# A change to a kernel

A Trainium2 kernel in raw Bass. Each change is traced through the code before it is run; then its result is given, and at the end why.

## The inputs

From the reference program:

~~~python
kernel_name = 'mk_adj_seq_d1_adj_r2_26f61b'
~~~

The reference program's inputs, by name, type and shape:

~~~text
x: float32 [4096, 256]
adj: int32 [4096, 4096]
L0_gnn_Wq: float32 [256, 256]
L0_gnn_bq: float32 [256]
L0_gnn_Wk: float32 [256, 256]
L0_gnn_bk: float32 [256]
L0_gnn_Wv: float32 [256, 256]
L0_gnn_bv: float32 [256]
L0_gnn_Wo: float32 [256, 256]
L0_gnn_bo: float32 [256]
L0_gnn_W1: float32 [1024, 256]
L0_gnn_b1: float32 [1024]
L0_gnn_W2: float32 [256, 1024]
L0_gnn_b2: float32 [256]
L0_gnn_ln1_g: float32 [256]
L0_gnn_ln1_b: float32 [256]
L0_gnn_ln2_g: float32 [256]
L0_gnn_ln2_b: float32 [256]
~~~

## The kernel

This version passes the check below. Parts that the changes do not touch are left out, as marked.

~~~python
from contextlib import ExitStack
import concourse.bass as bass
from concourse import mybir
# ... lines 4 to 10 stand in the diff
P = 128
N = 4096
D = 256
HEADS = 8
DK = D // HEADS
FF = 1024
EPS = 1e-5
TILES = N // P
GROUP = 4
GROUPS = TILES // GROUP
KC = D // P
FC = FF // P
SCALE = 1.0 / float(DK) ** 0.5
NEG = -1.0e9
MISSING = -1.0e30
BANK = 512
BANKS = 8
FOUND = 8
EDGES = [[0, 27, 94, 203, 353, 543, 774, 1047, 1360, 1713, 2108, 2544, 3020, 3537, N],
         [0, 448, 1792, N], [0, 448, 1792, N], [0, 1024, N]] + [[0, 1024, N]] * 4 + [[0, N]] * (TILES - 8)
ROOM = [16] + [8] * (TILES - 1)
CHUNKS = [1] + [2] * 7 + [3] * 8 + [3, 2, 2, 2] * 4
NSEG = [len(e) - 1 for e in EDGES]
NCH = [NSEG[t] * CHUNKS[t] for t in range(TILES)]
# ... lines 35 to 45 stand in the diff
class At:
    def __init__(self, g, j, g0):
        self.g = g + j // GROUP if j >= GROUP else g
        self.j = j % GROUP
        self.g0 = g0 + j // GROUP
        self.rep = GROUP * self.g0 + self.j
        self.par = self.rep % 2
# ... lines 53 to 66 left out
    def next(self):
        return At(self.g, self.j + 1, self.g0)
def build(nc, x, xT, adj, wqkvT, bq, bk, bqkv, woT, bo, w1T, b1, w2T, b2, g1, be1, g2, be2, out):
    with ExitStack() as ctx:
        def sb(name, shape, dt=F32):
            return ctx.enter_context(nc.sbuf_tensor(name, shape, dt))
        def sem(name):
            return ctx.enter_context(nc.semaphore(name))
        def flat(ap):
            return ap.rearrange("p a b -> p (a b)")
        ps = ctx.enter_context(nc.psum_tensor("ps", [P, BANKS, BANK], F32))
        QE, SMALL, ELL, POST, ME, ACC = 0, 2, 3, 4, 6, 7
        wqkv = sb("wqkv", [P, KC, 3 * D])
        wo = sb("wo", [P, KC, D])
        w1 = sb("w1", [P, KC, FF])
        w2 = sb("w2", [P, FC, D])
        bias_qkv = sb("bias_qkv", [P, 3 * D])
# ... lines 84 to 86 left out
        rows = {n: sb("row_" + n, [P, D]) for n in ("bo", "b2", "g1", "be1", "g2", "be2")}
        ident = sb("ident", [P, P])
        not_ident = sb("not_ident", [P, P])
        before = sb("before", [P, P])
# ... lines 91 to 99 left out
        q_all = sb("q_all", [P, TILES, D])
        kv_dram = nc.dram_tensor("kv_table", (N, 2 * D), F32, kind="Internal").ap()
        kv_self = [sb(f"kv_self{i}", [P, 2 * D]) for i in range(2)]
# ... lines 103 to 113 left out
        MOST = [max(NCH[i::2]) for i in range(2)]
# ... lines 115 to 117 left out
        spread = sb("spread", [P, REST * FOUND * HEADS])
        slot_hot = [sb(f"slot_hot{i}", [P, MOST[i] * (16 if i == 0 else 8)]) for i in range(2)]
        slot_of = [sb(f"slot_of{i}", [P, MOST[i]]) for i in range(2)]
# ... lines 121 to 134 stand in the diff
        recip = sb("recip", [P, HEADS])
        flag = sb("flag", [P, 1], I32)
        flag_f = sb("flag_f", [P, 1])
# ... lines 138 to 145 stand in the diff
        s_kv_out = [sem("s_kv_out0"), sem("s_kv_out1")]
        adj_loaded = [sem("adj_loaded0"), sem("adj_loaded1")]
        diag_clear = sem("diag_clear")
# ... lines 149 to 166 left out
        product_ready = sem("product_ready")
# ... lines 168 to 175 left out
        top_all_ready = sem("top_all_ready")
        me_ps = sem("me_ps")
        below_ready = sem("below_ready")
        probs_ready = sem("probs_ready")
        weighted = sem("weighted")
        acc_ps = sem("acc_ps")
# ... lines 182 to 196 left out
        post = {"g": GROUP, **views, **post_signals("p_")}
        ff_flat = flat(post_buffers["ffT"][:])
        xbuf = ff_flat[:, 0:2 * KC * GROUP * P].rearrange("p (b k n) -> p b k n", b=2, k=KC)
        words = NCH[0] * ROOM[0] * HEADS
        spread_of = [ff_flat[:, 0:words], spread[:]]
        rt_of = [ff_flat[:, words:words + NCH[0] * P].rearrange("p (c n) -> p c n", n=P), rt[0][:], rt[1][:]]
        lots = words + NCH[0] * P
        picked_of = [ff_flat[:, lots:lots + NCH[0] * ROOM[0]], picked[:]]
        absent_of = [ff_flat[:, lots + NCH[0] * ROOM[0]:lots + 2 * NCH[0] * ROOM[0]], absent[:]]
# ... lines 206 to 217 stand in the diff
        gstat = sb("gstat", [P, 4])
        gpost = {"g": 1, **{n: (v[:, 0:1] if n in ("ctx", "x", "h1", "stats", "mv", "rstd") else v) for n, v in views.items()},
                 **post_signals("g_")}
        gpost["ctxT"] = post_buffers["ctxT"][:, :, 0:P]
        gpost["ffT"] = post_buffers["ffT"][:, :, 0:P]
        (s_gx, s_gkt_ps, s_gkt, s_gadj, s_gmask, s_gdiag, s_gxq, s_gqt_ps, s_gqt, s_gscores, s_gmasked, s_gmax, s_gnm,
# ... lines 224 to 230 stand in the diff
        x_rows = x.rearrange("(t p) d -> p t d", p=P)
        out_rows = out.rearrange("(t p) d -> p t d", p=P)
        xT_cols = xT.rearrange("(k p) n -> p k n", p=P)
        def wait(eng, s, value):
            if not isinstance(value, int) or value > 0:
                eng.wait_ge(s, value)
        def unit_range(q):
            return q.total(U_AT)
        def per_unit(table, q, u):
            at = unit_range(q) + u
            return table[:, bass.ds(at, 1)] if not isinstance(at, int) else table[:, at:at + 1]
        def lists(q, u):
            if q.rep == 0:
# ... lines 244 to 249 stand in the diff
            a = adj_buf[q.par]
            cols = EDGES[q.rep]
            dve.wait_ge(adj_loaded[q.par], (q.g * 2 + q.j // 2 + 1) * 16)
            diag = a[:, bass.ds(q.t * P, P)] if not isinstance(q.t, int) else a[:, q.t * P:(q.t + 1) * P]
            wait(dve, extracted, q.t)
            nc.vector.tensor_tensor(diag, diag, not_ident[:], ALU.mult).then_inc(diag_clear, 1)
# ... lines 256 to 284 left out
        def count_act(act, q):
            act.wait_ge(diag_clear, q.t + 1)
            wait(act, counted, q.t)
            for u in range(q.nseg):
                lo, hi = EDGES[q.rep][u], EDGES[q.rep][u + 1]
                last = nc.scalar.activation(counted_out[:, lo:hi], adj_buf[q.par][:, lo:hi], ACT.Copy,
                                            accum_out=per_unit(counts, q, u))
            last.then_inc(counted, 1)
# ... lines 293 to 337 left out
        def distance_act(act, q):
            wait(act, me_ps, q.t - 1)
            if q.rep == 0:
                act.wait_ge(s_qkv_ps, TILES)
            act.wait_ge(starts_ready, q.g + 1)
            for u in range(q.nseg):
                w = q.per * P
                last = nc.scalar.activation(flat(rt_of[buf(q)])[:, u * w:(u + 1) * w], edge_no[:, 0:w], ACT.Abs,
                                            bias=per_unit(neg_mid, q, u))
            last.then_inc(distance, 1)
        def rt_dve(dve, q):
            dve.wait_ge(distance, q.t + 1)
            for u in range(q.nseg):
                w = q.per * P
                part = flat(rt_of[buf(q)])[:, u * w:(u + 1) * w]
                last = nc.vector.tensor_scalar(part, part, per_unit(half, q, u), None, ALU.is_le)
            last.then_inc(rt_ready, 1)
        def lists_pe(pe, q, prefixes):
            pe.wait_ge(rt_ready, q.t + 1)
            pe.wait_ge(starts_ready, prefixes)
            wait(pe, onehot_ready, q.t)
            w = q.room + 2
            for c in range(q.nch):
                last = nc.tensor.matmul(ps[:, SMALL, c * w:(c + 1) * w], rt_of[buf(q)][:, c, :], lists(q, c // q.per),
                                        start=True, stop=True)
            last.then_inc(lists_ps, 1)
        def hot(q):
            return slot_hot[q.par][:, 0:q.nch * q.room].rearrange("p (c k) -> p c k", k=q.room)
        def cols_dve(dve, q):
# ... lines 367 to 370 left out
            nc.vector.tensor_tensor(slots.rearrange("p (u c) -> p u c", c=q.per),
                                    edge_col[:, 0:q.per].unsqueeze(1).to_broadcast([P, q.nseg, q.per]),
                                    at[:, :, q.room].rearrange("p (u c) -> p u c", c=q.per), ALU.subtract).then_inc(slots_ready, 1)
            nc.vector.tensor_copy(row_of[q.par][:, 0:q.nch], at[:, :, q.room + 1])
            dve.wait_ge(slots_ready, q.t + 1)
            nc.vector.tensor_tensor(hot(q), slot_no[:, 0:q.room].unsqueeze(1).to_broadcast([P, q.nch, q.room]),
                                    slots.unsqueeze(2).to_broadcast([P, q.nch, q.room]), ALU.is_equal).then_inc(hot_ready, 1)
            dve.wait_ge(hot_ready, q.t + 1)
            wait(dve, cols_ready, q.t)
# ... lines 380 to 398 stand in the diff
            wait(act, acc_ps, q.t - 1)
            rows_at = bass.ds(q.t * P, P) if not isinstance(q.t, int) else slice(q.t * P, (q.t + 1) * P)
            act.dma_start(kv_self[q.par][:], kv_dram[rows_at, :]).then_inc(self_loaded[q.par], 16)
        def q_tile(q):
            return q_all[:, bass.ds(q.t, 1), :] if not isinstance(q.t, int) else q_all[:, q.t:q.t + 1, :]
        def fills(q):
# ... lines 405 to 411 stand in the diff
                    last = nc.tensor.matmul(ps[:, bank, c * D:(c + 1) * D], rt_of[buf(q)][:, c0 + c, :], flat(q_tile(q)),
                                            start=True, stop=True)
                last.then_inc(qe_ps, 1)
        def scores_dve(dve, q):
            dve.wait_ge(gathered[q.par], (q.total(G_AT) + q.nch) * 16)
            for bank, c0, n, place, number in fills(q):
# ... lines 418 to 442 stand in the diff
            pe.wait_ge(onehot_ready, q.t + 1)
            w = q.room * HEADS
            for u in range(q.nseg):
                for c in range(q.per):
                    k = u * q.per + c
                    bank, off = ELL + u * w // BANK, u * w % BANK
                    last = nc.tensor.matmul(ps[:, bank, off:off + w], onehot_of[buf(q)][:, k, :],
                                            spread_of[1 if q.rep else 0][:, k * w:(k + 1) * w], start=(c == 0), stop=(c == q.per - 1))
            last.then_inc(ell_ps, 1)
        def top_dve(dve, q):
            wait(dve, ell_masked, q.t)
            for u in range(q.nseg):
                last = nc.vector.tensor_scalar(absent_of[1 if q.rep else 0][:, u * q.room:(u + 1) * q.room], slot_no[:, 0:q.room], per_unit(counts, q, u), MISSING,
                                               ALU.is_ge, ALU.mult)
            last.then_inc(absent_ready, 1)
            dve.wait_ge(absent_ready, q.t + 1)
            dve.wait_ge(ell_ps, q.t + 1)
            k = q.nseg * q.room
            masked = spread_of[1 if q.rep else 0][:, 0:k * HEADS]
            src = flat(ps[:, ELL:ELL + (k * HEADS + BANK - 1) // BANK, :])[:, 0:k * HEADS]
            nc.vector.tensor_tensor(masked.rearrange("p (k h) -> p k h", h=HEADS), src.rearrange("p (k h) -> p k h", h=HEADS),
                                    absent_of[1 if q.rep else 0][:, 0:k].unsqueeze(2).to_broadcast([P, k, HEADS]), ALU.add).then_inc(ell_masked, 1)
# ... lines 465 to 488 stand in the diff
            last.then_inc(weighted, 1)
        def sum_pe(pe, q):
            pe.wait_ge(weighted, q.t + 1)
# ... lines 492 to 498 stand in the diff
            wait(dve, ctx_ready, q.t)
            nc.vector.reciprocal(recip[:], ps[:, ACC, 0:HEADS]).then_inc(recip_ready, 1)
            dve.wait_ge(recip_ready, q.t + 1)
            if q.j == 0:
                wait(dve, post["ctxT_ps"], q.g)
            nc.vector.tensor_tensor(post["ctx"][:, q.j, :].rearrange("p (h d) -> p h d", d=DK),
                                    ps[:, ACC, HEADS:HEADS + D].rearrange("p (h d) -> p h d", d=DK),
                                    recip[:].unsqueeze(2).to_broadcast([P, HEADS, DK]), ALU.mult).then_inc(ctx_ready, 1)
# ... lines 507 to 509 left out
        def post_store(sp, q, n, t):
            sp.wait_ge(q["final"], n + 1)
# ... lines 512 to 519 left out
        def post_pe_ctx(pe, q, n, bank, ctx_sem, ctx_value):
            pe.wait_ge(ctx_sem, ctx_value)
            wait(pe, q["res2"], n)
            transposed(pe, q["ctx"], q["g"], bank, q["ctxT_ps"])
        def post_pe_attn(pe, q, n, bank):
            pe.wait_ge(q["ctxT_done"], n + 1)
# ... lines 526 to 530 left out
        def post_pe_h1(pe, q, n, bank):
            pe.wait_ge(q["h1_done"], n + 1)
            transposed(pe, q["h1"], q["g"], bank, q["h1T_ps"])
        def post_pe_ff(pe, q, n, bank, fs):
            for f in fs:
                if f == 0:
                    pe.wait_ge(q["h1T"], n + 1)
                if f >= 2:
                    pe.wait_ge(q["ff"], n * FC + f - 1)
                for k in range(KC):
                    last = nc.tensor.matmul(ps[:, bank + f % 2, 0:q["g"] * P], w1[:, k, f * P:(f + 1) * P], q["ctxT"][:, k, :],
                                            start=(k == 0), stop=(k == KC - 1))
                last.then_inc(q["ff_ps"], 1)
        def post_pe_out(pe, q, n, bank, js):
            for j in js:
                if j == 0:
                    pe.wait_ge(q["ff"], (n + 1) * FC)
                for f in range(FC):
                    last = nc.tensor.matmul(ps[:, bank + j * D // BANK, j * D % BANK:j * D % BANK + D],
                                            q["ffT"][:, f, j * P:(j + 1) * P], w2[:, f, :], start=(f == 0), stop=(f == FC - 1))
                if j == q["g"] - 1:
                    last.then_inc(q["out_ps"], 1)
        def post_act_copy(act, q, n, bank, ready, done):
            w = KC * q["g"] * P
            act.wait_ge(q[ready], n + 1)
            src = flat(ps[:, bank:bank + (w + BANK - 1) // BANK, :])[:, 0:w]
            nc.scalar.copy(q["ctxT"], src.rearrange("p (k n) -> p k n", k=KC)).then_inc(q[done], 1)
        def post_act_ff(act, q, n, bank, fs):
            for f in fs:
                act.wait_ge(q["ff_ps"], n * FC + f + 1)
                nc.scalar.activation(q["ffT"][:, f, :], ps[:, bank + f % 2, 0:q["g"] * P], ACT.Relu,
                                     bias=bias_1T[:, f:f + 1]).then_inc(q["ff"], 1)
        def post_dve_sum(dve, q, n, bank, k):
            g = q["g"]
            w = g * D
            src = flat(ps[:, bank:bank + (w + BANK - 1) // BANK, :])[:, 0:w]
            ps_ready, other, add, res, mv_done = ((q["attn_ps"], q["x_biased"], q["x"], q["res1"], q["mv1"]) if k == 0 else
# ... lines 568 to 700 left out
        def general_dve(dve):
            with dve.Fori(0, TILES) as t:
                dve.wait_ge(s_gadj, (t + 1) * 16)
                nc.vector.tensor_tensor(gadj[:, bass.ds(t * P, P)], gadj[:, bass.ds(t * P, P)], ident[:], ALU.add).then_inc(s_gdiag, 1)
                dve.wait_ge(s_gdiag, t + 1)
                nc.vector.tensor_scalar(gmask, gadj, 0.0, NEG, ALU.is_equal, ALU.mult).then_inc(s_gmask, 1)
                dve.wait_ge(s_gmask, t + 1)
                for h in range(HEADS):
                    n = t * HEADS + h
                    dve.wait_ge(s_gscores, n + 1)
                    nc.vector.tensor_tensor(gS, flat(ps[:]), gmask, ALU.add).then_inc(s_gmasked, 1)
                    dve.wait_ge(s_gmasked, n + 1)
                    nc.vector.tensor_reduce(gstat[:, 0:1], gS, AX_X, ALU.max).then_inc(s_gmax, 1)
                    dve.wait_ge(s_gmax, n + 1)
                    nc.vector.tensor_scalar(gstat[:, 1:2], gstat[:, 0:1], -SCALE, None, ALU.mult).then_inc(s_gnm, 1)
# ... lines 716 to 719 left out
                    nc.vector.tensor_scalar(gpost["ctx"][:, 0, h * DK:(h + 1) * DK], ps[:, BANKS - 1, 0:DK], gstat[:, 3:4], None,
                                            ALU.mult).then_inc(s_gctx, 1)
# ... lines 722 to 725 left out
        def general(eng, path):
            eng.wait_ge(flag_ready, 1)
            eng.wait_ge(post["stored"], GROUPS * 16)
            raised = eng.value_load(flag[0:1, 0:1], min_val=0, max_val=1)
            with eng.If(raised > 0):
                path(eng)
            eng.wait_ge(flag_ready, 1)
        def loops(eng, group):
            group(0, 0)
            group(1, 1)
            with eng.Fori(2, 4) as g:
                group(g, 2)
            with eng.Fori(4, GROUPS - 1) as g:
                group(g, 4)
            group(GROUPS - 1, GROUPS - 1)
        block = ctx.enter_context(nc.Block())
        @block.sync
        def _(sp):
            def load_adj(q):
                wait(sp, extracted, q.t - 1)
# ... lines 746 to 763 stand in the diff
            general(sp, general_sync)
        @block.gpsimd
        def _(pool):
            for t, v in ((ident, 0.0), (neg_half, -0.5), (eps_col, EPS), (not_ident, 1.0), (before, 1.0), (all_ones, 1.0),
                         (ones8, 1)):
                nc.gpsimd.memset(t[:], v).then_inc(s_const, 1)
            for b in adj_buf:
                nc.gpsimd.memset(b[:, N:N + FOUND], 1).then_inc(s_const, 1)
            pool.wait_ge(s_const, 9)
            diagonal = [[-1, P]]
            nc.gpsimd.affine_select(out=ident[:], in_=ident[:], compare_op=ALU.not_equal, fill=1.0, base=0,
                                    pattern=diagonal, channel_multiplier=1).then_inc(s_const, 1)
            nc.gpsimd.affine_select(out=not_ident[:], in_=not_ident[:], compare_op=ALU.not_equal, fill=0.0, base=0,
                                    pattern=diagonal, channel_multiplier=1).then_inc(s_const, 1)
            nc.gpsimd.affine_select(out=before[:], in_=before[:], compare_op=ALU.is_gt, fill=0.0, base=0,
                                    pattern=[[1, P]], channel_multiplier=-1).then_inc(s_const, 1)
            exact = {"allow_small_or_imprecise_dtypes": True}
            nc.gpsimd.iota(row_1[:], [[1, P]], base=1, channel_multiplier=0, **exact).then_inc(s_const, 1)
            nc.gpsimd.iota(edge_no[:], [[1, 3 * P]], base=0, channel_multiplier=0, **exact).then_inc(s_const, 1)
            nc.gpsimd.iota(edge_col[:], [[P, 3]], base=0, channel_multiplier=1, **exact).then_inc(s_const, 1)
            nc.gpsimd.iota(slot_no[:], [[1, max(ROOM)]], base=0, channel_multiplier=0, **exact).then_inc(s_const, 1)
            nc.gpsimd.iota(first_idx[:, :, ROOM[0] + 1], [[0, NSEG[0]]], base=1, channel_multiplier=1, **exact).then_inc(s_const, 1)
            nc.gpsimd.iota(idx_all[:, :, FOUND + 1], [[0, UNITS - NSEG[0]]], base=1, channel_multiplier=1, **exact).then_inc(s_const, 1)
            u = 0
            while u < UNITS:
                t = [i for i in range(TILES) if U_AT[i] <= u < U_AT[i + 1]][0]
                end = t
                while end < TILES and CHUNKS[end] == CHUNKS[t]:
# ... lines 792 to 820 stand in the diff
                    if j == 0 and g0 > 0:
                        post_pool_bias(pool, post, n)
                    if j == 1 and g0 > 0:
                        post_pool_affine(pool, post, n, 0)
                    if j == 2 and g0 > 0:
                        post_pool_b2(pool, post, n)
# ... lines 827 to 834 left out
                post_pool_affine(pool, post, n, 1)
                post_store(pool, post, n, n * GROUP)
# ... lines 837 to 844 stand in the diff
            for name, src in (("bo", bo), ("b2", b2), ("g1", g1), ("be1", be1), ("g2", g2), ("be2", be2)):
                act.dma_start(rows[name][:], src.to_broadcast([P, D])).then_inc(s_weights, 16)
            def take(t, par, i):
                act.wait_ge(s_qkv_ps, t + 1)
                wait(act, s_kv_out[par], i * 16)
# ... lines 850 to 864 stand in the diff
            distance_act(act, At(0, 0, 0))
            distance_act(act, At(0, 1, 0))
            def group(g, g0):
                n = g - 1
                for j in range(GROUP):
                    q = At(g, j, g0)
# ... lines 871 to 888 stand in the diff
                        wait(act, post["res1"], g)
                        act.wait_ge(acc_ps, 1)
                        post_load(act, post, g, g * GROUP)
            loops(act, group)
            n = GROUPS - 1
            post_act_copy(act, post, n, POST, "ctxT_ps", "ctxT_done")
            post_act_copy(act, post, n, POST, "h1T_ps", "h1T")
            post_act_ff(act, post, n, POST, range(FC))
# ... lines 897 to 907 stand in the diff
                        for at, cols in ((bank, slice(D, 3 * D)), (bank + 1, slice(0, D))):
                            for k in range(KC):
                                last = nc.tensor.matmul(ps[:, at, 0:cols.stop - cols.start], xbuf[:, half_no, k, r * P:(r + 1) * P],
                                                        wqkv[:, k, cols], start=(k == 0), stop=(k == KC - 1))
                        last.then_inc(s_qkv_ps, 1)
            project(0)
# ... lines 914 to 957 stand in the diff
            n = GROUPS - 1
            post_pe_ctx(pe, post, n, POST, ctx_ready, TILES)
            post_pe_attn(pe, post, n, POST)
# ... lines 961 to 965 left out
        def _(dve):
            dve.wait_ge(s_const, CONSTS)
            dve.wait_ge(s_holds, HOLDS)
            def extract(g, j, g0):
                q = At(g, j, g0)
                extract_dve(dve, q, q.total(HUNT_AT))
# ... lines 972 to 975 left out
            with dve.Fori(2, 4) as g:
                for j in range(GROUP):
                    extract(g, j, 2)
# ... lines 979 to 1012 stand in the diff
            loops(dve, group)
            for n in (GROUPS - 2, GROUPS - 1):
                for k in ((1,) if n == GROUPS - 2 else (0, 1)):
                    post_dve_sum(dve, post, n, POST, k)
                    post_dve_norm(dve, post, n, k)
            nc.vector.tensor_reduce(flag_f[:], flat(bad[:]), AX_X, ALU.max).then_inc(flag_link, 1)
# ... lines 1019 to 1052 left out
~~~

## The check

Each version is built for the chip and then run in the instruction-level simulator with its race detector on. The run must end, and the outputs must be finite and agree with the reference within bounds. A version can fail by a data race, a semaphore race, a deadlock, NaN or inf, wrong values, a read of memory that it has not written, or a refusal by the build. The simulator fills memory that was never written with NaN and refuses most reads of bytes that still belong to an earlier tile. The race detector takes semaphore waits and drains, with what follows from them, as order. Queue order serves between TensorE's matmuls and transposes, except in the row-tile case below; on another engine it does not order a compute instruction's write after an earlier compute instruction's read, whatever the distance. It also counts as data races, when nothing orders them, two engines on one PSUM bank and 32-partition quadrant, reads included; two matmuls from different row tiles of one tiling mode into one bank and quadrant; and two Pool instructions in which different Q7 cores both read or both write the same 16 partitions, the cores being counted from each operand's start partition. A wait on an engine's compute instruction covers its earlier compute instructions. Most reads of SBUF or PSUM bytes last written under another tensor's name are refused, padding included.

## Change 1, to the kernel above

~~~diff
--- before.py
+++ after.py
@@ -4,7 +4,6 @@
 ALU = mybir.AluOpType
 ACT = mybir.ActivationFunctionType
 F32 = mybir.dt.float32
-BF16 = mybir.dt.bfloat16
 I32 = mybir.dt.int32
 U32 = mybir.dt.uint32
 AX_X = mybir.AxisListType.X
@@ -35,11 +34,13 @@
 FILLS = [(c + 1) // 2 for c in NCH]
 UNITS = sum(NSEG)
 AHEAD = 16
+LAG = 2
 def running(values):
     out = [0]
     for v in values:
         out.append(out[-1] + v)
     return out
+KV_AT = [0, NCH[0], 0, NCH[2]] + [NCH[2] + NCH[3], NCH[0], 0, NCH[2]] * (TILES // GROUP - 1)
 U_AT = running(NSEG)
 F_AT = running(FILLS)
 G_AT = [sum(NCH[i] for i in range(t % 2, t, 2)) for t in range(TILES + 2)]
@@ -121,14 +122,13 @@
         row_of = [sb(f"row_of{i}", [P, MOST[i]]) for i in range(2)]
         col_of = [sb(f"col_of{i}", [P, MOST[i]], U32) for i in range(2)]
         picked = sb("picked", [P, REST * FOUND])
-        kv = [sb(f"kv{i}", [P, MOST[i], 2 * D]) for i in range(2)]
+        kv_slots = sb("kv_slots", [P, NCH[0] + NCH[1], 2 * D])
         product = [sb(f"product{i}", [P, 2, D]) for i in range(2)]
-        product_self = sb("product_self", [P, D])
-        s_e = sb("s_e", [P, MOST[0], HEADS])
-        s_self = sb("s_self", [P, HEADS])
+        s_e = [sb(f"s_e{i}", [P, MOST[i], HEADS]) for i in range(2)]
+        s_self = [sb(f"s_self{i}", [P, HEADS]) for i in range(2)]
         absent = sb("absent", [P, max(NSEG[1:]) * FOUND])
         top = sb("top", [P, HEADS])
-        top_all = sb("top_all", [P, HEADS])
+        top_all = [sb(f"top_all{i}", [P, HEADS]) for i in range(2)]
         below = sb("below", [P, MOST[0] + 1, HEADS])
         spare_dve = sb("spare_dve", [P, GROUP])
         spare_pool = sb("spare_pool", [P, GROUP])
@@ -138,8 +138,10 @@
         s_const = sem("s_const")
         s_holds = sem("s_holds")
         HOLDS = len([t for t in range(TILES) if t == 0 or CHUNKS[t] != CHUNKS[t - 1]])
+        s_first_weights = sem("s_first_weights")
         s_weights = sem("s_weights")
         s_x = [sem("s_x0"), sem("s_x1")]
+        s_x_later = [sem("s_x_later0"), sem("s_x_later1")]
         s_qkv_ps = sem("s_qkv_ps")
         s_qkv_raw = sem("s_qkv_raw")
         s_qkv = sem("s_qkv")
@@ -206,12 +208,12 @@
         onehot_of = [x_h1[:].rearrange("p a b c -> p (a b c)")[:, 0:NCH[0] * P].rearrange("p (c n) -> p c n", n=P),
                      onehot[0][:], onehot[1][:]]
         gKT = q_all[:].rearrange("p t d -> p (t d)").rearrange("p (k n) -> p k n", k=KC)
-        gmask = flat(kv[0][:])[:, 0:N]
+        gmask = flat(kv_slots[:])[:, 0:N]
         gS = adj_buf[1][:, 0:N].bitcast(F32)
         gadj = adj_buf[0][:, 0:N]
         gXT = xbuf[:, 0]
         gx = xbuf[:, 1, :, 0:P]
-        g_small = flat(kv[1][:])
+        g_small = flat(kv_slots[:])[:, N:]
         gQT = g_small[:, 0:KC * P].rearrange("p (k n) -> p k n", k=KC)
         gPT = g_small[:, KC * P:KC * P + 8 * P]
         gV = g_small[:, KC * P + 8 * P:KC * P + 8 * P + TILES * DK].rearrange("p (t d) -> p t d", d=DK)
@@ -224,7 +226,7 @@
          s_gprobs, s_gpt_ps, s_gpt, s_gpv, s_grl, s_gctx, s_gv) = [sem(n) for n in (
             "s_gx s_gkt_ps s_gkt s_gadj s_gmask s_gdiag s_gxq s_gqt_ps s_gqt s_gscores s_gmasked s_gmax s_gnm "
             "s_gprobs s_gpt_ps s_gpt s_gpv s_grl s_gctx s_gv").split()]
-        WEIGHT_DMAS = 8 + len(rows)
+        WEIGHT_DMAS = 6 + len(rows)
         CONSTS = 18
         PT_TILES = 8
         PT_PARTS = TILES // PT_TILES
@@ -244,6 +246,8 @@
                 return first_idx[:, u, :]
             at = unit_range(q) + u - NSEG[0]
             return flat(idx_all[:, bass.ds(at, 1), :]) if not isinstance(at, int) else idx_all[:, at, :]
+        def kv(q):
+            return kv_slots[:, KV_AT[q.rep]:KV_AT[q.rep] + q.nch, :]
         def buf(q):
             return 0 if q.rep == 0 else 1 + q.par
         def extract_dve(dve, q, n):
@@ -380,19 +384,23 @@
             pick = picked_of[1 if q.rep else 0][:, 0:q.nch * q.room].rearrange("p (c k) -> p c k", k=q.room)
             nc.vector.tensor_tensor(pick, hot(q), at[:, :, 0:q.room], ALU.mult).then_inc(picked_ready, 1)
             dve.wait_ge(picked_ready, q.t + 1)
-            wait(dve, acc_ps, q.t - 1)
             with nc.allow_low_precision(reason="one whole number below 4096 and zeros"):
                 nc.vector.tensor_reduce(col_of[q.par][:, 0:q.nch], pick, AX_X, ALU.add).then_inc(cols_ready, 1)
+        def onehot_dve(dve, q):
+            wait(dve, acc_ps, q.t - 1)
             for c in range(q.nch):
                 last = nc.vector.tensor_scalar(onehot_of[buf(q)][:, c, :], row_1[:], row_of[q.par][:, c:c + 1], None, ALU.is_equal)
             last.then_inc(onehot_ready, 1)
         def gather_pool(pool, q):
             pool.wait_ge(cols_ready, q.t + 1)
-            wait(pool, acc_ps, q.t - 1)
+            if q.rep in (2, 3):
+                pool.wait_ge(acc_ps, 1)
+            else:
+                wait(pool, acc_ps, q.t - 3)
             if not isinstance(q.t, int):
                 nc.gpsimd.tensor_tensor(spare_pool[:, q.j:q.j + 1], eps_col[:, 0:1], eps_col[:, 0:1], ALU.add)
             for c in range(q.nch):
-                nc.gpsimd.indirect_dma_start(kv[q.par][:, c, :], None, kv_dram,
+                nc.gpsimd.indirect_dma_start(kv(q)[:, c, :], None, kv_dram,
                                              bass.IndirectOffsetOnAxis(ap=col_of[q.par][:, c:c + 1], axis=0)
                                              ).then_inc(gathered[q.par], 16)
         def self_load(act, q):
@@ -405,7 +413,7 @@
             for f in range(q.fills):
                 place = q.first_fill + f
                 yield QE + place % 2, 2 * f, min(2, q.nch - 2 * f), place, q.total(F_AT) + f
-        def spread_queries_pe(pe, q, only=None):
+        def spread_queries_pe(pe, q):
             for i, (bank, c0, n, place, number) in enumerate(fills(q)):
                 wait(pe, product_ready, number if place == 0 else number - 1)
                 for c in range(n):
@@ -418,25 +426,25 @@
                 dve.wait_ge(qe_ps, number + 1)
                 wait(dve, scores_ready, number if place == 0 else number - 1)
                 nc.vector.tensor_tensor(product[place % 2][:, 0:n, :], ps[:, bank, 0:n * D].rearrange("p (c d) -> p c d", d=D),
-                                        kv[q.par][:, c0:c0 + n, 0:D], ALU.mult).then_inc(product_ready, 1)
+                                        kv(q)[:, c0:c0 + n, 0:D], ALU.mult).then_inc(product_ready, 1)
                 dve.wait_ge(product_ready, number + 1)
                 if c0 == 0:
-                    wait(dve, below_ready, q.t)
-                nc.vector.tensor_reduce(s_e[:, c0:c0 + n, :].rearrange("p c h -> p (c h)"),
+                    wait(dve, below_ready, q.t - 1)
+                nc.vector.tensor_reduce(s_e[q.par][:, c0:c0 + n, :].rearrange("p c h -> p (c h)"),
                                         product[place % 2][:, 0:n, :].rearrange("p c (h d) -> p (c h) d", d=DK), AX_X, ALU.add
                                         ).then_inc(scores_ready, 1)
         def self_dve(dve, q):
             dve.wait_ge(self_loaded[q.par], (q.g * 2 + q.j // 2 + 1) * 16)
-            wait(dve, self_score, q.t)
-            nc.vector.tensor_tensor(product_self[:].unsqueeze(1), q_tile(q), kv_self[q.par][:, 0:D].unsqueeze(1), ALU.mult).then_inc(self_product, 1)
+            keys = kv_self[q.par][:, 0:D]
+            nc.vector.tensor_tensor(keys.unsqueeze(1), q_tile(q), keys.unsqueeze(1), ALU.mult).then_inc(self_product, 1)
             dve.wait_ge(self_product, q.t + 1)
-            nc.vector.tensor_reduce(s_self[:], product_self[:].rearrange("p (h d) -> p h d", d=DK), AX_X, ALU.add).then_inc(self_score, 1)
+            nc.vector.tensor_reduce(s_self[q.par][:], keys.rearrange("p (h d) -> p h d", d=DK), AX_X, ALU.add).then_inc(self_score, 1)
         def spread_dve(dve, q):
             dve.wait_ge(scores_ready, q.total(F_AT) + q.fills)
             w = q.room * HEADS
             dst = spread_of[1 if q.rep else 0][:, 0:q.nch * w].rearrange("p (c k h) -> p c k h", k=q.room, h=HEADS)
             nc.vector.tensor_tensor(dst, hot(q).unsqueeze(3).to_broadcast([P, q.nch, q.room, HEADS]),
-                                    s_e[:, 0:q.nch, :].unsqueeze(2).to_broadcast([P, q.nch, q.room, HEADS]), ALU.mult
+                                    s_e[q.par][:, 0:q.nch, :].unsqueeze(2).to_broadcast([P, q.nch, q.room, HEADS]), ALU.mult
                                     ).then_inc(spread_ready, 1)
         def ell_pe(pe, q):
             pe.wait_ge(spread_ready, q.t + 1)
@@ -465,24 +473,24 @@
             dve.wait_ge(ell_masked, q.t + 1)
             nc.vector.tensor_reduce(top[:], masked.rearrange("p (k h) -> p h k", h=HEADS), AX_X, ALU.max).then_inc(top_ready, 1)
             dve.wait_ge(top_ready, q.t + 1)
-            nc.vector.tensor_tensor(top_all[:], top[:], s_self[:], ALU.max).then_inc(top_all_ready, 1)
+            nc.vector.tensor_tensor(top_all[q.par][:], top[:], s_self[q.par][:], ALU.max).then_inc(top_all_ready, 1)
         def me_pe(pe, q):
             pe.wait_ge(top_all_ready, q.t + 1)
             for c in range(q.nch):
-                last = nc.tensor.matmul(ps[:, ME, c * HEADS:(c + 1) * HEADS], rt_of[buf(q)][:, c, :], top_all[:], start=True, stop=True)
+                last = nc.tensor.matmul(ps[:, ME, c * HEADS:(c + 1) * HEADS], rt_of[buf(q)][:, c, :], top_all[q.par][:], start=True, stop=True)
             last.then_inc(me_ps, 1)
         def below_dve(dve, q):
             dve.wait_ge(me_ps, q.t + 1)
-            nc.vector.tensor_tensor(below[:, q.nch, :], s_self[:], top_all[:], ALU.subtract)
-            nc.vector.tensor_tensor(flat(below[:, 0:q.nch, :]), flat(s_e[:, 0:q.nch, :]), ps[:, ME, 0:q.nch * HEADS], ALU.subtract
+            nc.vector.tensor_tensor(below[:, q.nch, :], s_self[q.par][:], top_all[q.par][:], ALU.subtract)
+            nc.vector.tensor_tensor(flat(below[:, 0:q.nch, :]), flat(s_e[q.par][:, 0:q.nch, :]), ps[:, ME, 0:q.nch * HEADS], ALU.subtract
                                     ).then_inc(below_ready, 1)
         def probs_act(act, q):
             act.wait_ge(below_ready, q.t + 1)
-            nc.scalar.activation(kv[q.par][:, 0:q.nch, D - HEADS:D], below[:, 0:q.nch, :], ACT.Exp, scale=SCALE)
+            nc.scalar.activation(kv(q)[:, :, D - HEADS:D], below[:, 0:q.nch, :], ACT.Exp, scale=SCALE)
             nc.scalar.activation(kv_self[q.par][:, D - HEADS:D], below[:, q.nch, :], ACT.Exp, scale=SCALE).then_inc(probs_ready, 1)
         def weight_dve(dve, q):
             dve.wait_ge(probs_ready, q.t + 1)
-            for v, p, n in ((kv[q.par][:, 0:q.nch, D:2 * D], kv[q.par][:, 0:q.nch, D - HEADS:D], q.nch),
+            for v, p, n in ((kv(q)[:, :, D:2 * D], kv(q)[:, :, D - HEADS:D], q.nch),
                             (kv_self[q.par][:, D:2 * D].unsqueeze(1), kv_self[q.par][:, D - HEADS:D].unsqueeze(1), 1)):
                 v = v.rearrange("p c (h d) -> p c h d", d=DK)
                 last = nc.vector.tensor_tensor(v, v, p.unsqueeze(3).to_broadcast([P, n, HEADS, DK]), ALU.mult)
@@ -492,7 +500,7 @@
             wait(pe, ctx_ready, q.t)
             w = slice(D - HEADS, 2 * D)
             for c in range(q.nch):
-                nc.tensor.matmul(ps[:, ACC, 0:D + HEADS], onehot_of[buf(q)][:, c, :], kv[q.par][:, c, w], start=(c == 0), stop=False)
+                nc.tensor.matmul(ps[:, ACC, 0:D + HEADS], onehot_of[buf(q)][:, c, :], kv(q)[:, c, w], start=(c == 0), stop=False)
             nc.tensor.matmul(ps[:, ACC, 0:D + HEADS], ident[:], kv_self[q.par][:, w], start=False, stop=True).then_inc(acc_ps, 1)
         def ctx_dve(dve, q):
             dve.wait_ge(acc_ps, q.t + 1)
@@ -746,18 +754,11 @@
                 wait(sp, counted, q.t - 1)
                 rows_at = bass.ds(q.t * P, P) if not isinstance(q.t, int) else slice(q.t * P, (q.t + 1) * P)
                 sp.dma_start(adj_buf[q.par][:, 0:N], adj[rows_at, :]).then_inc(adj_loaded[q.par], 16)
-            def load_x(c):
-                wait(sp, s_qkv_ps, (c - 1) * GROUP)
-                sp.dma_start(xbuf[:, c % 2], xT_cols[:, :, c * GROUP * P:(c + 1) * GROUP * P]).then_inc(s_x[c % 2], 16)
-            load_x(0)
-            load_x(1)
             load_adj(At(0, 0, 0))
-            load_adj(At(0, 1, 0))
-            for k in range(1, AHEAD // 2):
-                for t in (2 * k, 2 * k + 1):
-                    load_adj(At(t // GROUP, t % GROUP, t // GROUP))
-                if k + 1 < GROUPS:
-                    load_x(k + 1)
+            for c in range(2):
+                sp.dma_start(xbuf[:, c], xT_cols[:, :, c * GROUP * P:(c + 1) * GROUP * P]).then_inc(s_x[c], 16)
+            for t in range(1, AHEAD):
+                load_adj(At(t // GROUP, t % GROUP, t // GROUP))
             with sp.Fori(AHEAD // GROUP, GROUPS) as g:
                 for j in range(GROUP):
                     load_adj(At(g, j, AHEAD // GROUP))
@@ -792,29 +793,39 @@
                     end += 1
                 nc.gpsimd.memset(holds[:, u:U_AT[end]], float(CHUNKS[t] * P)).then_inc(s_holds, 1)
                 u = U_AT[end]
-            pool.wait_ge(s_weights, 16 * WEIGHT_DMAS)
-            with pool.Fori(0, TILES // 2) as i:
-                for par in range(2):
-                    t = i * 2 + par
-                    pool.wait_ge(s_qkv_raw, t + 1)
-                    nc.gpsimd.tensor_tensor(q_all[:, bass.ds(t, 1), :], q_all[:, bass.ds(t, 1), :],
-                                            bias_qkv[:, 0:D].unsqueeze(1), ALU.add)
-                    nc.gpsimd.tensor_tensor(kv_self[par][:], kv_self[par][:], bias_qkv[:, D:3 * D], ALU.add).then_inc(s_qkv, 1)
-                    pool.wait_ge(s_qkv, t + 1)
-                    pool.dma_start(kv_dram[bass.ds(t * P, P), :], kv_self[par][:]).then_inc(s_kv_out[par], 16)
+            pool.wait_ge(s_first_weights, 2 * 16)
+            def add_biases(t, par):
+                pool.wait_ge(s_qkv_raw, t + 1)
+                q_at = q_all[:, bass.ds(t, 1), :] if not isinstance(t, int) else q_all[:, t:t + 1, :]
+                nc.gpsimd.tensor_tensor(q_at, q_at, bias_qkv[:, 0:D].unsqueeze(1), ALU.add)
+                nc.gpsimd.tensor_tensor(kv_self[par][:], kv_self[par][:], bias_qkv[:, D:3 * D], ALU.add).then_inc(s_qkv, 1)
+                pool.wait_ge(s_qkv, t + 1)
+                rows_at = bass.ds(t * P, P) if not isinstance(t, int) else slice(t * P, (t + 1) * P)
+                pool.dma_start(kv_dram[rows_at, :], kv_self[par][:]).then_inc(s_kv_out[par], 16)
+            def project_pair(i, last):
+                for half_no in range(2):
+                    for r in range(GROUP):
+                        add_biases((i * 2 + half_no) * GROUP + r, r % 2)
+                    if not last:
+                        cols = ((i + 1) * 2 + half_no) * GROUP * P
+                        pool.dma_start(xbuf[:, half_no], xT_cols[:, :, bass.ds(cols, GROUP * P)]).then_inc(s_x_later[half_no], 16)
+            with pool.Fori(0, GROUPS // 2 - 1) as i:
+                project_pair(i, False)
+            project_pair(GROUPS // 2 - 1, True)
             for par in range(2):
                 pool.wait_ge(s_kv_out[par], TILES // 2 * 16)
             gather_pool(pool, At(0, 0, 0))
+            gather_pool(pool, At(0, 1, 0))
             def group(g, g0):
                 n = g - 1
                 for j in range(GROUP):
                     q = At(g, j, g0)
+                    if q.rep + 2 < TILES:
+                        gather_pool(pool, q.next().next())
                     if j == 0 and g0 > 1:
                         post_pool_rstd(pool, post, n - 1, 1)
                     if j == 1 and g0 > 0:
                         post_pool_rstd(pool, post, n, 0)
-                    if q.rep + 1 < TILES:
-                        gather_pool(pool, q.next())
                     if j == 0 and g0 > 1:
                         post_pool_affine(pool, post, n - 1, 1)
                         post_store(pool, post, n - 1, (n - 1) * GROUP)
@@ -837,8 +848,10 @@
             general(pool, general_pool)
         @block.scalar
         def _(act):
-            for dst, src in ((wqkv, wqkvT.rearrange("(k p) n -> p k n", p=P)), (bias_qkv, bqkv.to_broadcast([P, 3 * D])),
-                             (wo, woT.rearrange("(k p) n -> p k n", p=P)),
+            for dst, src in ((wqkv, wqkvT.rearrange("(k p) n -> p k n", p=P)), (bias_qkv, bqkv.to_broadcast([P, 3 * D]))):
+                act.dma_start(dst[:], src).then_inc(s_first_weights, 16)
+            count_act(act, At(0, 0, 0))
+            for dst, src in ((wo, woT.rearrange("(k p) n -> p k n", p=P)),
                              (w1, w1T.rearrange("(k p) n -> p k n", p=P)), (w2, w2T.rearrange("(k p) n -> p k n", p=P)),
                              (bias_qT, bq), (bias_kT, bk), (bias_1T, b1)):
                 act.dma_start(dst[:], src).then_inc(s_weights, 16)
@@ -850,15 +863,21 @@
                 nc.scalar.copy(kv_self[par][:], ps[:, 6 * par, :])
                 q_at = q_all[:, bass.ds(t, 1), :] if not isinstance(t, int) else q_all[:, t:t + 1, :]
                 nc.scalar.copy(q_at, ps[:, 6 * par + 1:6 * par + 2, 0:D]).then_inc(s_qkv_raw, 1)
-            for i in range(8):
+            for i in range(LAG):
                 take(2 * i, 0, i)
                 take(2 * i + 1, 1, i)
-                count_act(act, At(i // GROUP, i % GROUP, i // GROUP))
-            with act.Fori(2, 4) as g:
+            def take_and_count(g, g0):
                 for j in range(GROUP):
-                    for par in range(2):
-                        take(g * 8 + 2 * j + par, par, g * GROUP + j)
-                    count_act(act, At(g, j, 2))
+                    i = g * GROUP + j + LAG
+                    if GROUP * g0 + j + LAG < TILES // 2:
+                        take(i * 2, 0, i)
+                        take(i * 2 + 1, 1, i)
+                    if GROUP * g0 + j > 0:
+                        count_act(act, At(g, j, g0))
+            take_and_count(0, 0)
+            take_and_count(1, 1)
+            take_and_count(2, 2)
+            take_and_count(3, 3)
             for par in range(2):
                 act.wait_ge(s_kv_out[par], TILES // 2 * 16)
             self_load(act, At(0, 0, 0))
@@ -871,18 +890,17 @@
                     later = g0 > 0
                     if q.rep + 1 < TILES:
                         self_load(act, q.next())
-                    if j == 0 and later:
-                        post_act_copy(act, post, n, POST, "ctxT_ps", "ctxT_done")
-                    if j == 2 and later:
+                    if q.rep + 2 < TILES:
+                        distance_act(act, q.next().next())
+                    if later and j == 2:
                         post_act_copy(act, post, n, POST, "h1T_ps", "h1T")
-                        post_act_ff(act, post, n, POST, range(0, 4))
-                    if j == 3 and later:
+                    if later and j == 3:
                         post_act_ff(act, post, n, POST, range(6, 8))
                     probs_act(act, q)
-                    if j == 2 and later:
-                        post_act_ff(act, post, n, POST, range(4, 6))
-                    if q.rep + 2 < TILES:
-                        distance_act(act, q.next().next())
+                    if later and j == 0:
+                        post_act_copy(act, post, n, POST, "ctxT_ps", "ctxT_done")
+                    if later and j == 2:
+                        post_act_ff(act, post, n, POST, range(0, 6))
                     if g0 < 4:
                         count_act(act, At(g, j + AHEAD, g0))
                     if j == 3:
@@ -897,11 +915,13 @@
             general(act, general_act)
         @block.tensor
         def _(pe):
-            pe.wait_ge(s_weights, 16 * WEIGHT_DMAS)
-            pe.wait_ge(s_const, CONSTS)
+            pe.wait_ge(s_first_weights, 2 * 16)
             def project(i):
                 for half_no in range(2):
-                    pe.wait_ge(s_x[half_no], (i + 1) * 16)
+                    if isinstance(i, int):
+                        pe.wait_ge(s_x[half_no], 16)
+                    else:
+                        pe.wait_ge(s_x_later[half_no], i * 16)
                     for r in range(GROUP):
                         bank = 6 * (r % 2)
                         wait(pe, s_qkv_raw, (i * 2 + half_no) * GROUP + r - 1)
@@ -914,44 +934,51 @@
             with pe.Fori(1, GROUPS // 2) as i:
                 project(i)
             pe.wait_ge(s_qkv, TILES)
+            pe.wait_ge(s_weights, 16 * WEIGHT_DMAS)
+            pe.wait_ge(s_const, CONSTS)
             for g in range(4):
                 starts_pe(pe, g, g)
-            lists_pe(pe, At(0, 0, 0), 4)
-            spread_queries_pe(pe, At(0, 0, 0))
+            t0, t1 = At(0, 0, 0), At(0, 1, 0)
+            lists_pe(pe, t0, 4)
+            spread_queries_pe(pe, t0)
+            lists_pe(pe, t1, 4)
+            ell_pe(pe, t0)
+            spread_queries_pe(pe, t1)
+            me_pe(pe, t0)
             def group(g, g0):
                 n = g - 1
                 for j in range(GROUP):
                     q = At(g, j, g0)
                     later = g0 > 0
+                    if q.rep + 2 < TILES:
+                        lists_pe(pe, q.next().next(), g + 4 if g0 < 4 else GROUPS)
+                    if later and j == 2:
+                        post_pe_h1(pe, post, n, POST)
+                    if later and j == 3:
+                        post_pe_ff(pe, post, n, POST, range(6, 8))
                     if q.rep + 1 < TILES:
-                        lists_pe(pe, q.next(), g + 4 if g0 < 4 else GROUPS)
+                        ell_pe(pe, q.next())
                     if later and j == 0:
                         post_pe_ctx(pe, post, n, POST, ctx_ready, g * GROUP)
+                    if q.rep + 2 < TILES:
+                        spread_queries_pe(pe, q.next().next())
                     if later and j == 2:
-                        post_pe_ff(pe, post, n, POST, range(0, 2))
-                    if later and j == 3:
-                        post_pe_ff(pe, post, n, POST, range(6, 8))
-                    ell_pe(pe, q)
-                    if later and j == 2:
-                        post_pe_ff(pe, post, n, POST, range(2, 4))
+                        post_pe_ff(pe, post, n, POST, range(0, 3))
                     if later and j == 3:
                         post_pe_out(pe, post, n, POST, range(0, 1))
-                    me_pe(pe, q)
+                    sum_pe(pe, q)
+                    if later and j == 2:
+                        post_pe_ff(pe, post, n, POST, range(3, 4))
+                    if later and j == 3:
+                        post_pe_out(pe, post, n, POST, range(1, 2))
+                    if q.rep + 1 < TILES:
+                        me_pe(pe, q.next())
                     if later and j == 0:
                         post_pe_attn(pe, post, n, POST)
                     if later and j == 2:
-                        post_pe_ff(pe, post, n, POST, range(4, 5))
-                    if later and j == 3:
-                        post_pe_out(pe, post, n, POST, range(1, 2))
-                    sum_pe(pe, q)
-                    if later and j == 1:
-                        post_pe_h1(pe, post, n, POST)
-                    if later and j == 2:
-                        post_pe_ff(pe, post, n, POST, range(5, 6))
+                        post_pe_ff(pe, post, n, POST, range(4, 6))
                     if later and j == 3:
                         post_pe_out(pe, post, n, POST, range(2, 4))
-                    if q.rep + 1 < TILES:
-                        spread_queries_pe(pe, q.next())
                 if g0 < 4:
                     starts_pe(pe, g + 4, g0 + 4)
             loops(pe, group)
@@ -979,34 +1006,49 @@
                 starts_over(dve, g, 2)
             for g in range(4):
                 starts_dve(dve, g, g)
-            rt_dve(dve, At(0, 0, 0))
-            cols_dve(dve, At(0, 0, 0))
+            t0, t1 = At(0, 0, 0), At(0, 1, 0)
+            rt_dve(dve, t0)
+            cols_dve(dve, t0)
+            onehot_dve(dve, t0)
+            rt_dve(dve, t1)
+            scores_dve(dve, t0)
+            self_dve(dve, t0)
+            spread_dve(dve, t0)
+            cols_dve(dve, t1)
+            top_dve(dve, t0)
+            onehot_dve(dve, t1)
             def group(g, g0):
                 n = g - 1
                 for j in range(GROUP):
                     q = At(g, j, g0)
                     later = g0 > 0
+                    q1, q2 = q.next(), q.next().next()
+                    if q2.rep < TILES:
+                        rt_dve(dve, q2)
+                    if q1.rep < TILES:
+                        scores_dve(dve, q1)
+                    below_dve(dve, q)
+                    if q1.rep < TILES:
+                        self_dve(dve, q1)
+                        spread_dve(dve, q1)
+                    if q2.rep < TILES:
+                        cols_dve(dve, q2)
+                    weight_dve(dve, q)
                     if g0 > 1 and j == 0:
                         post_dve_sum(dve, post, n - 1, POST, 1)
                     if later and j == 1:
                         post_dve_sum(dve, post, n, POST, 0)
-                    if q.rep + 1 < TILES:
-                        rt_dve(dve, q.next())
-                    scores_dve(dve, q)
-                    self_dve(dve, q)
-                    spread_dve(dve, q)
+                    if q1.rep < TILES:
+                        top_dve(dve, q1)
+                    if g0 < 4:
+                        extract(g, j + AHEAD, g0)
                     if g0 > 1 and j == 0:
                         post_dve_norm(dve, post, n - 1, 1)
                     if later and j == 1:
                         post_dve_norm(dve, post, n, 0)
-                    if q.rep + 1 < TILES:
-                        cols_dve(dve, q.next())
-                    top_dve(dve, q)
-                    if g0 < 4:
-                        extract(g, j + AHEAD, g0)
-                    below_dve(dve, q)
-                    weight_dve(dve, q)
                     ctx_dve(dve, q)
+                    if q2.rep < TILES:
+                        onehot_dve(dve, q2)
                 if g0 < 4:
                     starts_over(dve, g + 4, g0 + 4)
                     starts_dve(dve, g + 4, g0 + 4)
~~~

### Trace

1. The hunks in order.
- `BF16` is dropped. `LAG = 2` and `KV_AT` are added.
- `kv[0]`, `kv[1]` become `kv_slots` (`NCH[0] + NCH[1]` chunks). `product_self` is gone. `s_e`, `s_self` and `top_all` become one per parity.
- `s_first_weights` and `s_x_later` are new, and `WEIGHT_DMAS` falls by 2.
- General-path aliases move onto `kv_slots`. `kv(q)` is added.
- `cols_dve` is split: one-hots move to `onehot_dve` with the `acc_ps` wait. `gather_pool` waits `acc_ps` at `q.t - 3`.
- `scores_dve`, `self_dve`, `spread_dve`, `top_dve`, `me_pe`, `below_dve`, `probs_act`, `weight_dve`, `sum_pe` use the new buffers.
- SP loads two x chunks; Pool reloads `xbuf` and gathers two tiles ahead. ACT has new take/count order. PE and DVE work on `q`, `q1` and `q2 = q.next().next()`.

2. Sizes. `NSEG[0]` is 14 and `NCH` is 14, 6, 6, 4, then 4 for tiles 4 to 7, 3 for 8 to 15, then 3, 2, 2, 2 repeated. `kv_slots` has 20 chunks, as the two old tensors did. `gmask` takes 4096 of 10240 words. SBUF growth is a few hundred bytes, less the 1 KiB of `product_self`. Remaining uses of `BF16` in left-out lines cannot be judged.

3. Do kv slots collide? Tile 0 has 0..13, tile 1 14..19, tile 2 0..5, tile 3 6..9, tile 4 10..13, tile 5 14..17, tile 6 0..3. Tiles 2 and 3 follow `pool.wait_ge(acc_ps, 1)`. Tile 4 waits for 1, tile 5 for 2 (tile 1 summed), tile 6 for 3 (tile 2 summed). Closed by `wait(pool, acc_ps, q.t - 3)`.

4. Start phase. Is `xbuf` overwritten too early? Pool has waited for `s_qkv_raw` of the fourth tile of the half, which follows its PE matmuls. PE waits `s_x[half_no]` at 16, then `s_x_later[half_no]` at `i * 16`. Seven reloads per half serve i = 1..7. ACT takes pairs 0 and 1, then pairs 2 to 15 through `i = g * GROUP + j + LAG`, and counts tiles 0 to 15. `take` keeps its `s_kv_out` wait. Closed.

5. Single buffers on DVE. `top` is rewritten in `top_dve(q1)` after `below_dve(q)` waited `me_ps`, which follows `top_all_ready` of q. `s_e[q.par]` and `s_self[q.par]` are rewritten after `wait(dve, below_ready, q.t - 1)`, covering `below_dve` of two tiles back. `below` is rewritten after the previous `probs_ready` wait in `weight_dve`. `spread` is rewritten after `me_ps`, and so after the previous top reduction. `self_dve` now multiplies in place over the keys and its reduce waits `self_product`; ACT writes `D - HEADS:D` only after `below_ready`. These close.

6. Cycles? PE `ell_pe(q1)` needs `spread_dve(q1)`, which needs `qe_ps` from the previous trip and `below_dve(q)`, whose `me_ps` also comes from the previous trip. `lists_pe(q2)` needs `rt_dve(q2)`, first in the DVE trip, and `onehot_dve(q1)`, last in the trip before. `sum_pe(q)` needs `weight_dve(q)`, which needs only ACT. `post_pe_ff(..., range(0, 3))` needs ff 0, which ACT issues after `probs_act(q)`, itself needing only `below_dve(q)`. No cycle appears.

7. Dynamic loops: does two-ahead keep the static shape right? `loops` runs `with eng.Fori(2, 4) as g: group(g, 2)`, so one body serves g = 2 and 3. At j = 3, `q.next().next()` is `At(g, 4, 2)`, that is (g + 1, 0, 3), and then (g + 1, 1, 3), with `rep = 4 * 3 + 1 = 13`. At g = 2 this is tile 13 with 3 chunks. At g = 3 it is tile 17, still with `rep` 13. `CHUNKS` has 1 + 7 + 8 = 16 entries before the repeated `3, 2, 2, 2`, so entry 16 is 3 and entry 17 is 2. One tile ahead (rep 12 for tile 16) agreed at 3 and 3; two tiles ahead gives 3 against 2.

8. What did two-ahead do before? Only `distance_act` used it. Computing 384 columns for tile 17 increments `distance` once either way. The new code adds `gather_pool`, `lists_pe`, `spread_queries_pe`, `rt_dve`, `cols_dve` and `onehot_dve` to it.

9. PE side of tile 17. With rep 13 `spread_queries_pe` makes 2 fills and increments `qe_ps` twice, while `scores_dve` at g = 4, j = 0 has rep 17 and 1 fill. `qe_ps` stays one ahead. Does a DVE read then outrun a matmul? `scores_dve(18)` comes after `ctx_dve(16)`, which waits for `sum_pe(16)`, issued on PE after `spread_queries_pe(18)`. That order holds the data, and the surplus here is not the first fault. Third-chunk one-hots are simply unused later.

10. Pool side of tile 17. `for c in range(q.nch)` is unrolled in the body, so three indirect DMAs each do `.then_inc(gathered[q.par], 16)` on `gathered[1]`. The consumer at g = 4, j = 0 is `q1 = At(g, 1, 4)`, rep 17: `dve.wait_ge(gathered[q.par], (q.total(G_AT) + q.nch) * 16)`. The odd tiles before 17 sum to 6 + 4 + 4 + 4 + 3·4 = 30, so the wait is 32·16 = 512. Nothing later holds the third DMA until after that wait; the three bring the semaphore from 480 to 528.

11. Is 512 proof of the first two? The Trainium skill's DMA page says DMAs are not completed in order, and that with two in flight on one semaphore a later one's engine increments can fill the count. Here the third DMA's 16 can stand in for the second's. The wait can be met by different increments. Could the left-out `total` absorb this? A two-chunk sum for tile 17 cannot serve: the count already posted for odd tiles under 17 is 480, and the third increment lies beyond it.

12. Further on, `scores_dve` for tile 19 waits (32 + 2)·16 = 544. The base is already 528, so one of its two gathers suffices and slot 7 can be read while its DMA writes. That is the same fault, met one odd tile later. The read of slot 15 at tile 17 is also exposed, behind the ambiguous wait.

13. Weighing: the count mismatch follows from printed `CHUNKS`, `loops`, `At` and `gather_pool`, and holds on every schedule. It is met first at tile 17's wait on `gathered[1]`, as a wait that different DMA increments can satisfy. Next likeliest is a report as a data race on `kv_slots`. The forecast is a semaphore race.

Verdict before the run: it fails with a semaphore race (chance of passing: 6 in 100).

### Result

The version deadlocked.

~~~text
DeadlockException: Deadlock detected!
simulate(): machine quiescent with 43 timeline(s) still parked — deadlock:
  core 0 I-1286: parked on SemWait { wait: SyncWait { sync_type: semaphore, id: 146, ant_name: Some("me_ps"), wait_mode: sem_ge_imm, wait_value: Some(1), wait_reg: None }, receive_overhead_ns: 4 }
  core 0 I-128: parked on SemWait { wait: SyncWait { sync_type: semaphore, id: 118, ant_name: Some("extracted"), wait_mode: sem_ge_reg, wait_value: None, wait_reg: Some("SP_tmp_118") }, receive_overhead_ns: 0 }
  core 0 I-2294: parked on SemWait { wait: SyncWait { sync_type: semaphore, id: 136, ant_name: Some("product_ready"), wait_mode: sem_ge_imm, wait_value: Some(8), wait_reg: None }, receive_overhead_ns: 29 }
[cut]
~~~

## Trying a fix

The message, which is cut, shows one wait for `me_ps` at 1 and one for `product_ready` at 8. Tile 0 has 7 fills and tile 1 has 3, numbers 7 to 9. PE's `spread_queries_pe(pe, t1)` needs product 8 for fill 9. That product comes in `scores_dve(dve, q1)`, behind `rt_dve(dve, q2)`, which needs `distance_act` of tile 2, which needs `me_ps` 1. `me_pe(pe, t0)` stands behind the stuck spread. The trip repeats this: tile 2 also has 3 fills, and its third blocks `sum_pe` and `me_pe(q1)`, which DVE and ACT need first. The patch puts both spreads behind `me_pe`; moving only `rt_dve` would leave tile 2 stuck at `ctx_dve`. The separate tile 17 miscount of steps 7 to 12 also needs groups 2 and 3 built with their own `g0`.

~~~diff
--- before.py
+++ after.py
@@ -742,6 +742,6 @@
             group(0, 0)
             group(1, 1)
-            with eng.Fori(2, 4) as g:
-                group(g, 2)
+            group(2, 2)
+            group(3, 3)
             with eng.Fori(4, GROUPS - 1) as g:
                 group(g, 4)
@@ -944,6 +944,6 @@
             lists_pe(pe, t1, 4)
             ell_pe(pe, t0)
+            me_pe(pe, t0)
             spread_queries_pe(pe, t1)
-            me_pe(pe, t0)
             def group(g, g0):
                 n = g - 1
@@ -961,6 +961,4 @@
                     if later and j == 0:
                         post_pe_ctx(pe, post, n, POST, ctx_ready, g * GROUP)
-                    if q.rep + 2 < TILES:
-                        spread_queries_pe(pe, q.next().next())
                     if later and j == 2:
                         post_pe_ff(pe, post, n, POST, range(0, 3))
@@ -974,4 +972,6 @@
                     if q.rep + 1 < TILES:
                         me_pe(pe, q.next())
+                    if q.rep + 2 < TILES:
+                        spread_queries_pe(pe, q.next().next())
                     if later and j == 0:
                         post_pe_attn(pe, post, n, POST)
~~~

`me_ps` now rises before a third fill can block PE, so ACT and DVE reach the product it needs, for tiles 1 and 2 alike. Tiles with at most two fills wait only for earlier products. Groups 2 and 3 written out give tile 17 its two chunks, so `gathered` and `qe_ps` match. The risks are left-out lines of `At` or `group` that treat these `g0` values otherwise, and a race the deadlock hid; passing is more likely than not. Chance of passing: 70 in 100.

The patched version passed the check.

The pass shows that the printed cycle is gone and that no other fault shows in the simulator; the patched version was not run on a chip. The patch cures the fault. Spreads with at most two fills also move behind `sum_pe` and `me_pe`, which this cycle did not require. In "product 8 for fill 9" the 8 is the count in `product_ready`: the missing product is that of fill number 7, the first of tile 1. "also needs groups 2 and 3 built with their own `g0`" is too strong: only group 3 miscounts, so only group 3 needed a body of its own, and no run tested that hunk alone.

## Why change 1 failed

The deciding rule comes from the code: each queue runs in order, so a wait that only later work of its own queue can release, directly or through other queues, never ends. The Trainium skill's page on debugging hangs names an unsatisfiable set of waits as a usual cause, so a chip would hang too.

Before the change, `spread_queries_pe(pe, q.next())` stood last in the PE trip, behind `me_pe` and `sum_pe`. For tiles with more than two fills, the DVE and ACT work ahead of a tile's first product then waited for nothing behind that tile's spread.

The trace in hindsight. Step 6 went wrong. It followed `ell_pe(q1)`, `lists_pe(q2)` and `sum_pe(q)` in a loop trip and ended "No cycle appears". It never walked the preamble and never tested `wait(pe, product_ready, number if place == 0 else number - 1)` inside `spread_queries_pe`. That wait lets at most two fills run ahead of their products, and 6 chunks give 3.

Step 13's "met first at tile 17" is therefore false: the run stops before tile 1's scores are complete.

Step 4's "Seven reloads per half serve i = 1..7" is also false. `GROUPS` is 8 and `GROUPS // 2` is 4, so three reloads per half serve i = 1..3. The counts still match between Pool and PE, so this did not change the outcome.

The arithmetic of steps 7, 8 and 10 to 12 agrees with the printed code: the body with rep 13 gathers 3 chunks for tile 17, which has 2. The wait values in steps 10 to 12 also rest on the left-out `total`, taken to give each tile's own running sum. No run reached it. The patched version lacks this fault, because `group(3, 3)` makes the tile two ahead of its last one rep 17.

To carry over. When work that fills a buffer of limited depth is moved ahead in its queue, compare each tile's fill count with the depth and, in the preamble as well as the loop, follow the extra fill's wait through every queue back to its own.
